# A change to a kernel

A Trainium2 kernel in Tile for eight cores. Each change is traced through the code before it is run; then its result is given, and at the end why.

## The inputs

From the reference program:

~~~python
kernel_name = 'mk_flamingo_gated_d1_seqx_r4_1268f4'
~~~

The reference program's inputs, by name, type and shape, before any split over the cores:

~~~text
x: bfloat16 [32, 112, 256]
ctx_1024: bfloat16 [32, 375, 256]
g_xattn: bfloat16 [1]
g_ffn: bfloat16 [1]
L0_xattn_ln_m_g: bfloat16 [256]
L0_xattn_ln_m_b: bfloat16 [256]
L0_xattn_ln_l_g: bfloat16 [256]
L0_xattn_ln_l_b: bfloat16 [256]
L0_xattn_Wq: bfloat16 [256, 1024]
L0_xattn_Wkv: bfloat16 [256, 2048]
L0_xattn_Wout: bfloat16 [1024, 256]
L0_ffn_gate_w: bfloat16 [256, 8]
L0_ffn_w1: bfloat16 [8, 256, 1024]
L0_ffn_b1: bfloat16 [8, 1024]
L0_ffn_w2: bfloat16 [8, 1024, 256]
L0_ffn_b2: bfloat16 [8, 256]
~~~

## The kernel

This version passes the check below.

~~~python
from contextlib import ExitStack
import concourse.bass as bass
import concourse.tile as tile
from concourse import mybir
F32 = mybir.dt.float32
BF = mybir.dt.bfloat16
U32 = mybir.dt.uint32
ALU = mybir.AluOpType
ACT = mybir.ActivationFunctionType
AX = mybir.AxisListType
PSUM = bass.MemoryType.PSUM
NB, LQ, LC, D = 4, 112, 375, 256
H, DH, INNER = 16, 64, 1024
E, F = 8, 1024
EPS = 1e-5
CORES = ("core_a", "core_b", "hbm")
def input_shard_spec():
    return {"x": (CORES, None, None), "ctx_1024": (CORES, None, None)}
def kernel(tc, ins, outs):
    nc = tc.nc
    x, ctx = ins["x"], ins["ctx_1024"]
    wq, wkv, wout = ins["L0_xattn_Wq"], ins["L0_xattn_Wkv"], ins["L0_xattn_Wout"]
    gate_w, w1, b1, w2, b2 = (ins["L0_ffn_" + k] for k in ("gate_w", "w1", "b1", "w2", "b2"))
    out = outs[0]
    with tc.sbuf_pool(name="const", bufs=1) as cp, ExitStack() as stack, \
            tc.tile_pool(name="psum", bufs=2, space=PSUM) as pp:
        wp = stack.enter_context(tc.sbuf_pool(name="work", bufs=2))
        ctx_sb = [cp.tile([125, 3, D], BF, name=f"ctx{b}") for b in range(NB)]
        x_sb = cp.tile([LQ, NB, D], BF, name="x_sb")
        wkv_sb = cp.tile([128, 2, 2 * INNER], BF, name="wkv_sb")
        wq_sb = cp.tile([128, 2, INNER], BF, name="wq_sb")
        wout_sb = cp.tile([128, 8, D], BF, name="wout_sb")
        lnv = cp.tile([8, 128], BF, name="lnv")
        gg = cp.tile([128, 2], BF, name="gg")
        w1_sb = [cp.tile([128, 2, F], BF, name=f"w1_{e}") for e in range(E)]
        w2_sb = [cp.tile([128, 8, D], BF, name=f"w2_{e}") for e in range(E)]
        gate_sb = cp.tile([128, 2, E], BF, name="gate_sb")
        b1r = cp.tile([64, 128], BF, name="b1r")
        b2_sb = cp.tile([E, D], BF, name="b2_sb")
        wkv_v = wkv[:, :].rearrange("(k p) n -> p k n", p=128)
        nc.sync.dma_start(out=ctx_sb[0][:], in_=ctx[0].rearrange("(c p) d -> p c d", p=125))
        nc.scalar.dma_start(out=x_sb[:], in_=x[:, :, :].rearrange("b p d -> p b d"))
        for i, n in enumerate(("ln_m_g", "ln_m_b", "ln_l_g", "ln_l_b")):
            nc.gpsimd.dma_start(out=lnv[2 * i:2 * i + 2, :],
                                in_=ins["L0_xattn_" + n][:].rearrange("(k p) -> k p", p=128))
        nc.sync.dma_start(out=wkv_sb[:, :, 0:INNER], in_=wkv_v[:, :, 0:INNER])
        nc.scalar.dma_start(out=wq_sb[:], in_=wq[:, :].rearrange("(k p) n -> p k n", p=128))
        nc.sync.dma_start(out=wkv_sb[:, :, INNER:], in_=wkv_v[:, :, INNER:])
        for b in range(1, NB):
            nc.sync.dma_start(out=ctx_sb[b][:], in_=ctx[b].rearrange("(c p) d -> p c d", p=125))
        nc.gpsimd.dma_start(out=gg[:, 0:1], in_=ins["g_xattn"][:].partition_broadcast(128))
        nc.gpsimd.dma_start(out=gg[:, 1:2], in_=ins["g_ffn"][:].partition_broadcast(128))
        nc.sync.dma_start(out=wout_sb[:], in_=wout[:, :].rearrange("(k p) n -> p k n", p=128))
        nc.gpsimd.dma_start(out=gate_sb[:], in_=gate_w[:, :].rearrange("(k p) e -> p k e", p=128))
        nc.gpsimd.dma_start(out=b1r[:], in_=b1[:, :].rearrange("e (f p) -> (e f) p", p=128))
        nc.gpsimd.dma_start(out=b2_sb[:], in_=b2[:, :])
        for e in range(E):
            nc.sync.dma_start(out=w1_sb[e][:], in_=w1[e].rearrange("(k p) n -> p k n", p=128))
            nc.sync.dma_start(out=w2_sb[e][:], in_=w2[e].rearrange("(k p) n -> p k n", p=128))
        ident = cp.tile([128, 128], BF, name="ident")
        nc.gpsimd.memset(ident[:], 1.0)
        nc.gpsimd.affine_select(out=ident[:], in_=ident[:], compare_op=ALU.is_equal, fill=0.0,
                                base=0, pattern=[[-1, 128]], channel_multiplier=1)
        mhalf = cp.tile([128, 4], F32, name="mhalf")
        nc.gpsimd.memset(mhalf[:], -0.5)
        mone = cp.tile([128, 1], F32, name="mone")
        nc.gpsimd.memset(mone[:], -1.0)
        iota8 = cp.tile([128, E], F32, name="iota8")
        nc.gpsimd.iota(iota8[:], pattern=[[1, E]], base=0, channel_multiplier=0,
                       allow_small_or_imprecise_dtypes=True)
        tg = cp.tile([128, 2], F32, name="tg")
        nc.scalar.activation(out=tg[:], in_=gg[:], func=ACT.Tanh)
        lng = cp.tile([128, 8], F32, name="lng")
        ps = pp.tile([128, 8], BF, name="mm", bufs=3)
        nc.tensor.transpose(ps[:], lnv[:], ident[0:8, 0:8])
        nc.vector.tensor_copy(out=lng[:], in_=ps[:])
        b1T = cp.tile([128, 64], F32, name="b1T")
        xT = cp.tile([128, 2, NB * LQ + 16], BF, name="xT")
        nc.gpsimd.memset(xT[:, :, NB * LQ:], 0.0)
        x1 = cp.tile([LQ, NB, D], F32, name="x1")
        wts = cp.tile([LQ, NB, E], F32, name="wts")
        wT = cp.tile([E, NB, LQ], BF, name="wT")
        rec = cp.tile([128, NB * H], F32, name="rec")
        KTa = wp.tile([128, NB, 8, 504], BF, name="KTa", bufs=1)
        QTa = wp.tile([128, NB, 8, LQ], BF, name="QTa", bufs=1)
        Va = wp.tile([125, NB, 4, H, DH + 1], BF, name="Va", bufs=1)
        KT, QT, V = ([t[:, b] for b in range(NB)] for t in (KTa, QTa, Va))
        nc.gpsimd.memset(KTa[:, :, :, 487:504], 0.0)
        nc.gpsimd.memset(Va[:, :, :, :, DH:DH + 1], 1.0)
        KS = [(0, 125), (125, 125), (250, 125), (375, 112)]
        def layer_stats(mv, src, j):
            st = wp.tile([128, 6], F32, name="bnst", bufs=4)
            p = src.shape[0]
            nc.vector.bn_stats(out=st[0:p, :], in_=src)
            nc.vector.bn_aggr(out=mv[0:p, j, :], in_=st[0:p, :])
        xnTs = {}
        def norm(b):
            mv = wp.tile([128, 4, 2], F32, name="mv")
            for c in range(3):
                layer_stats(mv, ctx_sb[b][:, c, :], c)
                yield
            layer_stats(mv, x_sb[:, b, :], 3)
            rs = wp.tile([128, 4], F32, name="rs")
            nc.gpsimd.tensor_scalar(out=rs[0:125, 0:3], in0=mv[0:125, 0:3, 1], scalar1=1.0, scalar2=EPS,
                                    op0=ALU.mult, op1=ALU.add)
            nc.gpsimd.tensor_scalar(out=rs[0:LQ, 3:4], in0=mv[0:LQ, 3:4, 1], scalar1=1.0 + EPS,
                                    scalar2=EPS * EPS, op0=ALU.mult, op1=ALU.add)
            nc.gpsimd.tensor_tensor(out=rs[0:125, 0:3], in0=rs[0:125, 0:3], in1=mhalf[0:125, 0:3], op=ALU.pow)
            nc.gpsimd.tensor_tensor(out=rs[0:LQ, 3:4], in0=rs[0:LQ, 3:4], in1=mhalf[0:LQ, 3:4], op=ALU.pow)
            yield
            xn = wp.tile([125, 4, D], BF, name="xn")
            for c in range(4):
                p = KS[c][1]
                src = ctx_sb[b][:, c, :] if c < 3 else x_sb[:, b, :]
                eng = nc.vector if b == 0 else nc.gpsimd
                eng.tensor_scalar(out=xn[0:p, c, :], in0=src, scalar1=mv[0:p, c, 0:1],
                                  scalar2=rs[0:p, c:c + 1], op0=ALU.subtract, op1=ALU.mult)
            yield
            yield
            pt = pp.tile([128, 2, 4, 128], BF, name="mm", bufs=3)
            for c in range(4):
                p = KS[c][1]
                for k in range(2):
                    nc.tensor.transpose(pt[:, k, c, 0:p], xn[0:p, c, k * 128:(k + 1) * 128], ident[0:p, 0:p])
            xnT = xnTs[b] = wp.tile([128, 2, 487], BF, name="xnT")
            for k in range(2):
                nc.scalar.activation(out=xnT[:, k, 0:LC].rearrange("p (c n) -> p c n", c=3), in_=pt[:, k, 0:3, 0:125],
                                     func=ACT.Identity, scale=lng[:, k:k + 1], bias=lng[:, 2 + k:3 + k])
                nc.vector.tensor_scalar(out=xnT[:, k, LC:487], in0=pt[:, k, 3, 0:LQ], scalar1=lng[:, 4 + k:5 + k],
                                        scalar2=lng[:, 6 + k:7 + k], op0=ALU.mult, op1=ALU.add)
            yield
        def proj_q(b, g):
            pq = pp.tile([128, 4, LQ], F32, name="mm", bufs=3)
            for j in range(4):
                i = 4 * g + j
                for k in range(2):
                    nc.tensor.matmul(pq[:, j, :], lhsT=wq_sb[:, k, i * 128:(i + 1) * 128], rhs=xnTs[b][:, k, LC:487],
                                     start=k == 0, stop=k == 1)
            nc.vector.tensor_copy(out=QT[b][:, 4 * g:4 * g + 4, :], in_=pq[:])
        def proj_k(b, i):
            pk = pp.tile([128, 512], F32, name="mm", bufs=3)
            for k in range(2):
                nc.tensor.matmul(pk[:, 0:487], lhsT=wkv_sb[:, k, i * 128:(i + 1) * 128], rhs=xnTs[b][:, k, :],
                                 start=k == 0, stop=k == 1)
            nc.vector.tensor_copy(out=KT[b][:, i, 0:487], in_=pk[:, 0:487])
        def proj_v(b, u):
            c, n = u // 2, u % 2
            s, p = KS[c]
            pv = pp.tile([128, 512], F32, name="mm", bufs=3)
            for k in range(2):
                nc.tensor.matmul(pv[0:p, :], lhsT=xnTs[b][:, k, s:s + p],
                                 rhs=wkv_sb[:, k, INNER + n * 512:INNER + (n + 1) * 512],
                                 start=k == 0, stop=k == 1)
            nc.scalar.copy(out=V[b][0:p, c, n * 8:(n + 1) * 8, 0:DH],
                           in_=pv[0:p, :].rearrange("p (h d) -> p h d", d=DH))
        def project(b):
            for i in range(8):
                if i % 4 == 0:
                    proj_q(b, i // 4)
                proj_k(b, i)
                proj_v(b, i)
                yield
        PT = [wp.tile([128, 2 * 448 + 16], BF, name=f"PT{i}", bufs=1) for i in range(3)]
        for t in PT:
            nc.gpsimd.memset(t[:, 896:], 0.0)
        osbs, pos = {}, {}
        def scores(b, i):
            psc = pp.tile([128, 2, 512], F32, name="s")
            for c in range(4):
                s, p = KS[c]
                for hh in range(2):
                    r = slice(hh * 64, hh * 64 + 64)
                    nc.tensor.matmul(psc[:, hh, c * LQ:(c + 1) * LQ], lhsT=KT[b][r, i, s:s + 128],
                                     rhs=QT[b][r, i, :], start=True, stop=True)
            nc.scalar.activation(out=PT[i % 3][:, 0:896].rearrange("p (h n) -> p h n", h=2), in_=psc[:, :, 0:448],
                                 func=ACT.Exp, scale=DH ** -0.5)
        def values(b, i):
            if i == 0:
                osbs[b] = wp.tile([LQ, H, DH], BF, name="osb")
            if i % 2 == 0:
                pos[b] = pp.tile([128, 4, DH + 1], F32, name="o", bufs=1)
            po, g = pos[b], i // 2
            for hh in range(2):
                h = 2 * i + hh
                for c in range(4):
                    p = KS[c][1]
                    o = hh * 448 + c * LQ
                    nc.tensor.matmul(po[:, h % 4, :], lhsT=PT[i % 3][0:p, o:o + 128], rhs=V[b][0:p, c, h, :],
                                     start=c == 0, stop=c == 3)
            if i % 2 == 1:
                rc = rec[0:LQ, b * H + 4 * g:b * H + 4 * g + 4]
                nc.vector.reciprocal(out=rc, in_=po[0:LQ, :, DH])
                nc.vector.tensor_tensor(out=osbs[b][:, 4 * g:4 * g + 4, :], in0=po[0:LQ, :, 0:DH],
                                        in1=rc.unsqueeze(2).to_broadcast([LQ, 4, DH]), op=ALU.mult)
        def after(b):
            pt = pp.tile([128, 8, LQ], BF, name="mm", bufs=3)
            of = osbs[b][:].rearrange("p h d -> p (h d)")
            for i in range(8):
                nc.tensor.transpose(pt[:, i, :], of[:, i * 128:(i + 1) * 128], ident[0:LQ, 0:LQ])
            oT = wp.tile([128, 8, LQ], BF, name="oT")
            nc.vector.tensor_copy(out=oT[:], in_=pt[:])
            yield
            pa = pp.tile([128, D], F32, name="mm", bufs=3)
            for i in range(8):
                nc.tensor.matmul(pa[0:LQ, :], lhsT=oT[:, i, :], rhs=wout_sb[:, i, :], start=i == 0, stop=i == 7)
            nc.vector.scalar_tensor_tensor(out=x1[:, b, :], in0=pa[0:LQ, :], scalar=tg[0:LQ, 0:1], in1=x_sb[:, b, :],
                                           op0=ALU.mult, op1=ALU.add)
            mv = wp.tile([128, 1, 2], F32, name="mv2")
            layer_stats(mv, x1[:, b, :], 0)
            rs = wp.tile([128, 1], F32, name="rs2")
            nc.gpsimd.tensor_scalar(out=rs[0:LQ, :], in0=mv[0:LQ, :, 1], scalar1=1.0, scalar2=EPS,
                                    op0=ALU.mult, op1=ALU.add)
            nc.gpsimd.tensor_tensor(out=rs[0:LQ, :], in0=rs[0:LQ, :], in1=mhalf[0:LQ, 0:1], op=ALU.pow)
            yield
            xf = wp.tile([LQ, D], F32, name="xf")
            nc.vector.tensor_scalar(out=xf[:], in0=x1[:, b, :], scalar1=mv[0:LQ, 0, 0:1], scalar2=rs[0:LQ, :],
                                    op0=ALU.subtract, op1=ALU.mult)
            hl = wp.tile([LQ, 2, D], BF, name="hl")
            nc.vector.tensor_copy(out=hl[:, 0, :], in_=xf[:])
            nc.vector.tensor_tensor(out=hl[:, 1, :], in0=xf[:], in1=hl[:, 0, :], op=ALU.subtract)
            yield
            pt = pp.tile([128, 2, 2, LQ], BF, name="mm", bufs=3)
            for j in range(2):
                for k in range(2):
                    nc.tensor.transpose(pt[:, j, k, :], hl[:, j, k * 128:(k + 1) * 128], ident[0:LQ, 0:LQ])
            lo = wp.tile([128, 2, LQ], BF, name="lo")
            nc.vector.tensor_copy(out=xT[:, :, b * LQ:(b + 1) * LQ], in_=pt[:, 0, :, :])
            nc.vector.tensor_copy(out=lo[:], in_=pt[:, 1, :, :])
            yield
            pl = pp.tile([128, E], F32, name="mm", bufs=3)
            n = 0
            for src in (xT[:, :, b * LQ:(b + 1) * LQ], lo[:]):
                for k in range(2):
                    nc.tensor.matmul(pl[0:LQ, :], lhsT=src[:, k, :], rhs=gate_sb[:, k, :], start=n == 0, stop=n == 3)
                    n += 1
            lg = wp.tile([LQ, E], F32, name="lg")
            nc.vector.tensor_copy(out=lg[:], in_=pl[0:LQ, :])
            mx = wp.tile([LQ, 8], F32, name="mx")
            ix = wp.tile([LQ, 8], U32, name="ix")
            ixf = wp.tile([LQ, 2], F32, name="ixf")
            nc.vector.max(out=mx[:], in_=lg[:])
            nc.vector.max_index(out=ix[:], in_max=mx[:], in_values=lg[:])
            nc.vector.tensor_copy(out=ixf[:], in_=ix[:, 0:2])
            wv = wp.tile([LQ, 2], F32, name="wv")
            nc.gpsimd.tensor_tensor(out=wv[:, 1:2], in0=mx[:, 1:2], in1=mx[:, 0:1], op=ALU.subtract)
            yield
            nc.scalar.activation(out=wv[:, 1:2], in_=wv[:, 1:2], func=ACT.Exp)
            nc.gpsimd.tensor_scalar(out=wv[:, 0:1], in0=wv[:, 1:2], scalar1=1.0, scalar2=None, op0=ALU.add)
            nc.gpsimd.tensor_tensor(out=wv[:, 0:1], in0=wv[:, 0:1], in1=mone[0:LQ, :], op=ALU.pow)
            nc.gpsimd.tensor_tensor(out=wv[:, 1:2], in0=wv[:, 1:2], in1=wv[:, 0:1], op=ALU.mult)
            t = wp.tile([LQ, E], F32, name="t8")
            nc.gpsimd.tensor_scalar(out=t[:], in0=iota8[0:LQ, :], scalar1=ixf[:, 0:1], scalar2=wv[:, 0:1],
                                    op0=ALU.is_equal, op1=ALU.mult)
            nc.gpsimd.tensor_scalar(out=wts[:, b, :], in0=iota8[0:LQ, :], scalar1=ixf[:, 1:2], scalar2=wv[:, 1:2],
                                    op0=ALU.is_equal, op1=ALU.mult)
            nc.gpsimd.tensor_tensor(out=wts[:, b, :], in0=wts[:, b, :], in1=t[:], op=ALU.add)
            wb = wp.tile([LQ, E], BF, name="wb")
            nc.gpsimd.tensor_copy(out=wb[:], in_=wts[:, b, :])
            yield
            pw = pp.tile([128, LQ], BF, name="mm", bufs=3)
            nc.tensor.transpose(pw[0:E, :], wb[:], ident[0:LQ, 0:LQ])
            nc.vector.tensor_copy(out=wT[:, b, :], in_=pw[0:E, :])
            yield
        def step(g):
            if g is not None:
                next(g, None)
        def drain(g):
            if g is not None:
                for _ in g:
                    pass
        if True:
            drain(norm(0))
            for i in range(8):
                if i % 4 == 0:
                    proj_q(0, i // 4)
                proj_v(0, i)
                if i == 7:
                    proj_k(0, 0)
            drain(norm(1))
            aft = None
            for b in range(NB):
                prj = project(b + 1) if b + 1 < NB else None
                nrm = norm(b + 2) if b + 2 < NB else None
                for i in range(8):
                    scores(b, i)
                    if b == 0 and i < 7:
                        proj_k(0, i + 1)
                    step(prj)
                    if i:
                        values(b, i - 1)
                    elif b:
                        values(b - 1, 7)
                        aft = after(b - 1)
                    step(nrm)
                    if i:
                        step(aft)
                drain(aft)
                drain(nrm)
                aft = None
            values(NB - 1, 7)
            drain(after(NB - 1))
        stack.close()
        wp = stack.enter_context(tc.sbuf_pool(name="work2", bufs=2, reuse_waits="tile"))
        pb = pp.tile([128, 64], BF, name="mm", bufs=3)
        nc.tensor.transpose(pb[:], b1r[:], ident[0:64, 0:64])
        nc.vector.tensor_copy(out=b1T[:], in_=pb[:])
        acc = cp.tile([LQ, NB, D], F32, name="acc")
        for b in range(NB):
            p2 = pp.tile([128, D], F32, name="mm", bufs=3)
            nc.tensor.matmul(p2[0:LQ, :], lhsT=wT[:, b, :], rhs=b2_sb[:], start=True, stop=True)
            nc.vector.tensor_copy(out=acc[:, b, :], in_=p2[0:LQ, :])
        for e in range(E):
            hT = wp.tile([128, 8, NB * LQ + 16], BF, name="hT")
            nc.gpsimd.memset(hT[:, :, NB * LQ:], 0.0)
            for f in range(8):
                ph = pp.tile([128, 2, 512], F32, name="s")
                for k in range(2):
                    nc.tensor.matmul(ph[:, 0, 0:NB * LQ], lhsT=w1_sb[e][:, k, f * 128:(f + 1) * 128],
                                     rhs=xT[:, k, 0:NB * LQ], start=k == 0, stop=k == 1)
                nc.scalar.activation(out=hT[:, f, 0:NB * LQ], in_=ph[:, 0, 0:NB * LQ], func=ACT.Gelu,
                                     bias=b1T[:, e * 8 + f:e * 8 + f + 1])
            for b in range(NB):
                py = pp.tile([128, D], F32, name="mm", bufs=3)
                for f in range(8):
                    nc.tensor.matmul(py[:], lhsT=hT[:, f, b * LQ:b * LQ + 128], rhs=w2_sb[e][:, f, :],
                                     start=f == 0, stop=f == 7)
                nc.vector.scalar_tensor_tensor(out=acc[:, b, :], in0=py[0:LQ, :], scalar=wts[:, b, e:e + 1],
                                               in1=acc[:, b, :], op0=ALU.mult, op1=ALU.add)
        mine = cp.tile([LQ, NB * D], BF, name="mine")
        every = wp.tile([LQ, 8, NB * D], BF, name="every", bufs=1)
        for b in range(NB):
            nc.vector.scalar_tensor_tensor(out=mine[:, b * D:(b + 1) * D], in0=acc[:, b, :], scalar=tg[0:LQ, 1:2],
                                           in1=x1[:, b, :], op0=ALU.mult, op1=ALU.add)
        with tc.collective(replica_groups=[list(range(8))], shared_outs=[every[:]], sems=1) as cc:
            (recv,) = cc.sems
            cc.remote_dma_broadcast_einops(every[:], mine[:], remote_sem=recv, repeat="R p f -> S p R f")
            cc.wait_inc(recv, 16, acquire=[every[:]])
        nc.sync.dma_start(out=out[:, :, :].rearrange("(r b) p d -> p r b d", r=8),
                          in_=every[:].rearrange("p r (b d) -> p r b d", d=D))
~~~

## The check

Each version is built for the chip and then run in the instruction-level simulator with its race detector on. The run must end, and the outputs must be finite and agree with the reference within bounds. A version can fail by a data race, a semaphore race, a deadlock, NaN or inf, wrong values, a read of memory that it has not written, or a refusal by the build. The simulator fills memory that was never written with NaN and refuses most reads of bytes that still belong to an earlier tile. Tile gives a tile its slot at its first write; tiles of one tag take their slots in the order in which the code first writes them, while other ready work may be reordered; a deadlock over slots is found when the kernel is built.

## Change 1, to the kernel above

~~~diff
--- before.py
+++ after.py
@@ -1,3 +1,4 @@
+import math
 from contextlib import ExitStack
 import concourse.bass as bass
 import concourse.tile as tile
@@ -5,6 +6,7 @@
 F32 = mybir.dt.float32
 BF = mybir.dt.bfloat16
 U32 = mybir.dt.uint32
+I32 = mybir.dt.int32
 ALU = mybir.AluOpType
 ACT = mybir.ActivationFunctionType
 AX = mybir.AxisListType
@@ -13,6 +15,7 @@
 H, DH, INNER = 16, 64, 1024
 E, F = 8, 1024
 EPS = 1e-5
+W = 2 * LQ
 CORES = ("core_a", "core_b", "hbm")
 def input_shard_spec():
     return {"x": (CORES, None, None), "ctx_1024": (CORES, None, None)}
@@ -24,6 +27,7 @@
     out = outs[0]
     with tc.sbuf_pool(name="const", bufs=1) as cp, ExitStack() as stack, \
             tc.tile_pool(name="psum", bufs=2, space=PSUM) as pp:
+        mp = stack.enter_context(tc.sbuf_pool(name="moe", bufs=1))
         wp = stack.enter_context(tc.sbuf_pool(name="work", bufs=2))
         ctx_sb = [cp.tile([125, 3, D], BF, name=f"ctx{b}") for b in range(NB)]
         x_sb = cp.tile([LQ, NB, D], BF, name="x_sb")
@@ -35,8 +39,10 @@
         w1_sb = [cp.tile([128, 2, F], BF, name=f"w1_{e}") for e in range(E)]
         w2_sb = [cp.tile([128, 8, D], BF, name=f"w2_{e}") for e in range(E)]
         gate_sb = cp.tile([128, 2, E], BF, name="gate_sb")
-        b1r = cp.tile([64, 128], BF, name="b1r")
-        b2_sb = cp.tile([E, D], BF, name="b2_sb")
+        b1_sb = cp.tile([128, F], BF, name="b1_sb")
+        nc.gpsimd.memset(b1_sb[:], 0.0)
+        b2_sb = cp.tile([128, D], BF, name="b2_sb")
+        nc.gpsimd.memset(b2_sb[:], 0.0)
         wkv_v = wkv[:, :].rearrange("(k p) n -> p k n", p=128)
         nc.sync.dma_start(out=ctx_sb[0][:], in_=ctx[0].rearrange("(c p) d -> p c d", p=125))
         nc.scalar.dma_start(out=x_sb[:], in_=x[:, :, :].rearrange("b p d -> p b d"))
@@ -52,8 +58,8 @@
         nc.gpsimd.dma_start(out=gg[:, 1:2], in_=ins["g_ffn"][:].partition_broadcast(128))
         nc.sync.dma_start(out=wout_sb[:], in_=wout[:, :].rearrange("(k p) n -> p k n", p=128))
         nc.gpsimd.dma_start(out=gate_sb[:], in_=gate_w[:, :].rearrange("(k p) e -> p k e", p=128))
-        nc.gpsimd.dma_start(out=b1r[:], in_=b1[:, :].rearrange("e (f p) -> (e f) p", p=128))
-        nc.gpsimd.dma_start(out=b2_sb[:], in_=b2[:, :])
+        nc.gpsimd.dma_start(out=b1_sb[0:E, :], in_=b1[:, :])
+        nc.gpsimd.dma_start(out=b2_sb[0:E, :], in_=b2[:, :])
         for e in range(E):
             nc.sync.dma_start(out=w1_sb[e][:], in_=w1[e].rearrange("(k p) n -> p k n", p=128))
             nc.sync.dma_start(out=w2_sb[e][:], in_=w2[e].rearrange("(k p) n -> p k n", p=128))
@@ -74,19 +80,39 @@
         ps = pp.tile([128, 8], BF, name="mm", bufs=3)
         nc.tensor.transpose(ps[:], lnv[:], ident[0:8, 0:8])
         nc.vector.tensor_copy(out=lng[:], in_=ps[:])
-        b1T = cp.tile([128, 64], F32, name="b1T")
-        xT = cp.tile([128, 2, NB * LQ + 16], BF, name="xT")
-        nc.gpsimd.memset(xT[:, :, NB * LQ:], 0.0)
+        iotaW = cp.tile([128, W], BF, name="iotaW")
+        nc.gpsimd.iota(iotaW[:], pattern=[[1, W]], base=1, channel_multiplier=0, allow_small_or_imprecise_dtypes=True)
+        iotaF = cp.tile([128, 2 * W], BF, name="iotaF")
+        nc.gpsimd.iota(iotaF[:], pattern=[[1, 2 * W]], base=-W, channel_multiplier=0,
+                       allow_small_or_imprecise_dtypes=True)
+        ones = cp.tile([LQ, 128], BF, name="ones")
+        nc.gpsimd.memset(ones[:], 1.0)
+        upper = cp.tile([LQ, LQ], BF, name="upper")
+        nc.gpsimd.memset(upper[:], 1.0)
+        nc.gpsimd.affine_select(out=upper[:], in_=upper[:], compare_op=ALU.is_gt, fill=0.0,
+                                base=0, pattern=[[1, LQ]], channel_multiplier=-1)
+        sel = cp.tile([128, E, W], BF, name="sel")
+        nc.gpsimd.memset(sel[:], 1.0)
+        nc.gpsimd.affine_select(out=sel[:], in_=sel[:], compare_op=ALU.is_equal, fill=0.0,
+                                base=0, pattern=[[-1, E], [0, W]], channel_multiplier=1)
+        euler = cp.tile([128, 1], F32, name="euler")
+        nc.gpsimd.memset(euler[:], math.e)
         x1 = cp.tile([LQ, NB, D], F32, name="x1")
-        wts = cp.tile([LQ, NB, E], F32, name="wts")
-        wT = cp.tile([E, NB, LQ], BF, name="wT")
+        hi = cp.tile([128, NB, D], BF, name="hi")
+        nc.gpsimd.memset(hi[:], 0.0)
+        grs = [cp.tile([128, E], F32, name=f"gr{b}") for b in range(NB)]
+        for t in grs:
+            nc.gpsimd.memset(t[:], 0.0)
+        ixf = cp.tile([LQ, NB, 2], F32, name="ixf")
+        wv = cp.tile([LQ, NB, 2], F32, name="wv")
+        mem = cp.tile([LQ, NB, 2, E], BF, name="mem")
         rec = cp.tile([128, NB * H], F32, name="rec")
-        KTa = wp.tile([128, NB, 8, 504], BF, name="KTa", bufs=1)
-        QTa = wp.tile([128, NB, 8, LQ], BF, name="QTa", bufs=1)
-        Va = wp.tile([125, NB, 4, H, DH + 1], BF, name="Va", bufs=1)
-        KT, QT, V = ([t[:, b] for b in range(NB)] for t in (KTa, QTa, Va))
-        nc.gpsimd.memset(KTa[:, :, :, 487:504], 0.0)
-        nc.gpsimd.memset(Va[:, :, :, :, DH:DH + 1], 1.0)
+        KT = [wp.tile([128, 8, 504], BF, name=f"KT{i}", bufs=1) for i in range(2)] * 2
+        QT = [wp.tile([128, 8, LQ], BF, name=f"QT{i}", bufs=1) for i in range(2)] * 2
+        V = [wp.tile([125, 4, H, DH + 1], BF, name=f"V{i}", bufs=1) for i in range(2)] * 2
+        for i in range(2):
+            nc.gpsimd.memset(KT[i][:, :, 487:504], 0.0)
+            nc.gpsimd.memset(V[i][:, :, :, DH:DH + 1], 1.0)
         KS = [(0, 125), (125, 125), (250, 125), (375, 112)]
         def layer_stats(mv, src, j):
             st = wp.tile([128, 6], F32, name="bnst", bufs=4)
@@ -108,7 +134,7 @@
             nc.gpsimd.tensor_tensor(out=rs[0:125, 0:3], in0=rs[0:125, 0:3], in1=mhalf[0:125, 0:3], op=ALU.pow)
             nc.gpsimd.tensor_tensor(out=rs[0:LQ, 3:4], in0=rs[0:LQ, 3:4], in1=mhalf[0:LQ, 3:4], op=ALU.pow)
             yield
-            xn = wp.tile([125, 4, D], BF, name="xn")
+            xn = wp.tile([125, 4, D], BF, name="xn", bufs=1)
             for c in range(4):
                 p = KS[c][1]
                 src = ctx_sb[b][:, c, :] if c < 3 else x_sb[:, b, :]
@@ -122,7 +148,7 @@
                 p = KS[c][1]
                 for k in range(2):
                     nc.tensor.transpose(pt[:, k, c, 0:p], xn[0:p, c, k * 128:(k + 1) * 128], ident[0:p, 0:p])
-            xnT = xnTs[b] = wp.tile([128, 2, 487], BF, name="xnT")
+            xnT = xnTs[b] = wp.tile([128, 2, 487], BF, name=f"xnT{b % 2}", bufs=1)
             for k in range(2):
                 nc.scalar.activation(out=xnT[:, k, 0:LC].rearrange("p (c n) -> p c n", c=3), in_=pt[:, k, 0:3, 0:125],
                                      func=ACT.Identity, scale=lng[:, k:k + 1], bias=lng[:, 2 + k:3 + k])
@@ -197,7 +223,7 @@
             of = osbs[b][:].rearrange("p h d -> p (h d)")
             for i in range(8):
                 nc.tensor.transpose(pt[:, i, :], of[:, i * 128:(i + 1) * 128], ident[0:LQ, 0:LQ])
-            oT = wp.tile([128, 8, LQ], BF, name="oT")
+            oT = wp.tile([128, 8, LQ], BF, name="oT", bufs=1)
             nc.vector.tensor_copy(out=oT[:], in_=pt[:])
             yield
             pa = pp.tile([128, D], F32, name="mm", bufs=3)
@@ -212,55 +238,129 @@
                                     op0=ALU.mult, op1=ALU.add)
             nc.gpsimd.tensor_tensor(out=rs[0:LQ, :], in0=rs[0:LQ, :], in1=mhalf[0:LQ, 0:1], op=ALU.pow)
             yield
-            xf = wp.tile([LQ, D], F32, name="xf")
+            xf = wp.tile([LQ, D], F32, name="xf", bufs=1)
             nc.vector.tensor_scalar(out=xf[:], in0=x1[:, b, :], scalar1=mv[0:LQ, 0, 0:1], scalar2=rs[0:LQ, :],
                                     op0=ALU.subtract, op1=ALU.mult)
-            hl = wp.tile([LQ, 2, D], BF, name="hl")
-            nc.vector.tensor_copy(out=hl[:, 0, :], in_=xf[:])
-            nc.vector.tensor_tensor(out=hl[:, 1, :], in0=xf[:], in1=hl[:, 0, :], op=ALU.subtract)
+            lo = wp.tile([LQ, D], BF, name="lo", bufs=1)
+            nc.vector.tensor_copy(out=hi[0:LQ, b, :], in_=xf[:])
+            nc.vector.tensor_tensor(out=lo[:], in0=xf[:], in1=hi[0:LQ, b, :], op=ALU.subtract)
             yield
             pt = pp.tile([128, 2, 2, LQ], BF, name="mm", bufs=3)
-            for j in range(2):
+            for j, src in enumerate((hi[0:LQ, b, :], lo[:])):
                 for k in range(2):
-                    nc.tensor.transpose(pt[:, j, k, :], hl[:, j, k * 128:(k + 1) * 128], ident[0:LQ, 0:LQ])
-            lo = wp.tile([128, 2, LQ], BF, name="lo")
-            nc.vector.tensor_copy(out=xT[:, :, b * LQ:(b + 1) * LQ], in_=pt[:, 0, :, :])
-            nc.vector.tensor_copy(out=lo[:], in_=pt[:, 1, :, :])
+                    nc.tensor.transpose(pt[:, j, k, :], src[:, k * 128:(k + 1) * 128], ident[0:LQ, 0:LQ])
+            xT = wp.tile([128, 2, 2, LQ], BF, name="xT", bufs=1)
+            nc.vector.tensor_copy(out=xT[:], in_=pt[:])
             yield
             pl = pp.tile([128, E], F32, name="mm", bufs=3)
-            n = 0
-            for src in (xT[:, :, b * LQ:(b + 1) * LQ], lo[:]):
-                for k in range(2):
-                    nc.tensor.matmul(pl[0:LQ, :], lhsT=src[:, k, :], rhs=gate_sb[:, k, :], start=n == 0, stop=n == 3)
-                    n += 1
+            for n in range(4):
+                nc.tensor.matmul(pl[0:LQ, :], lhsT=xT[:, n // 2, n % 2, :], rhs=gate_sb[:, n % 2, :],
+                                 start=n == 0, stop=n == 3)
             lg = wp.tile([LQ, E], F32, name="lg")
             nc.vector.tensor_copy(out=lg[:], in_=pl[0:LQ, :])
             mx = wp.tile([LQ, 8], F32, name="mx")
             ix = wp.tile([LQ, 8], U32, name="ix")
-            ixf = wp.tile([LQ, 2], F32, name="ixf")
             nc.vector.max(out=mx[:], in_=lg[:])
             nc.vector.max_index(out=ix[:], in_max=mx[:], in_values=lg[:])
-            nc.vector.tensor_copy(out=ixf[:], in_=ix[:, 0:2])
-            wv = wp.tile([LQ, 2], F32, name="wv")
-            nc.gpsimd.tensor_tensor(out=wv[:, 1:2], in0=mx[:, 1:2], in1=mx[:, 0:1], op=ALU.subtract)
-            yield
-            nc.scalar.activation(out=wv[:, 1:2], in_=wv[:, 1:2], func=ACT.Exp)
-            nc.gpsimd.tensor_scalar(out=wv[:, 0:1], in0=wv[:, 1:2], scalar1=1.0, scalar2=None, op0=ALU.add)
-            nc.gpsimd.tensor_tensor(out=wv[:, 0:1], in0=wv[:, 0:1], in1=mone[0:LQ, :], op=ALU.pow)
-            nc.gpsimd.tensor_tensor(out=wv[:, 1:2], in0=wv[:, 1:2], in1=wv[:, 0:1], op=ALU.mult)
-            t = wp.tile([LQ, E], F32, name="t8")
-            nc.gpsimd.tensor_scalar(out=t[:], in0=iota8[0:LQ, :], scalar1=ixf[:, 0:1], scalar2=wv[:, 0:1],
-                                    op0=ALU.is_equal, op1=ALU.mult)
-            nc.gpsimd.tensor_scalar(out=wts[:, b, :], in0=iota8[0:LQ, :], scalar1=ixf[:, 1:2], scalar2=wv[:, 1:2],
-                                    op0=ALU.is_equal, op1=ALU.mult)
-            nc.gpsimd.tensor_tensor(out=wts[:, b, :], in0=wts[:, b, :], in1=t[:], op=ALU.add)
-            wb = wp.tile([LQ, E], BF, name="wb")
-            nc.gpsimd.tensor_copy(out=wb[:], in_=wts[:, b, :])
-            yield
-            pw = pp.tile([128, LQ], BF, name="mm", bufs=3)
-            nc.tensor.transpose(pw[0:E, :], wb[:], ident[0:LQ, 0:LQ])
-            nc.vector.tensor_copy(out=wT[:, b, :], in_=pw[0:E, :])
-            yield
+            nc.vector.tensor_copy(out=ixf[:, b, :], in_=ix[:, 0:2])
+            w0, w1_ = wv[:, b, 0:1], wv[:, b, 1:2]
+            nc.gpsimd.tensor_tensor(out=w1_, in0=mx[:, 1:2], in1=mx[:, 0:1], op=ALU.subtract)
+            nc.gpsimd.tensor_tensor(out=w1_, in0=euler[0:LQ, :], in1=w1_, op=ALU.pow)
+            nc.gpsimd.tensor_scalar(out=w0, in0=w1_, scalar1=1.0, scalar2=None, op0=ALU.add)
+            nc.gpsimd.tensor_tensor(out=w0, in0=w0, in1=mone[0:LQ, :], op=ALU.pow)
+            nc.gpsimd.tensor_tensor(out=w1_, in0=w1_, in1=w0, op=ALU.mult)
+            yield
+            t = wp.tile([LQ, 2, E], BF, name="t8")
+            nc.vector.tensor_scalar(out=t[:, 0, :], in0=iota8[0:LQ, :], scalar1=ixf[:, b, 0:1], scalar2=None,
+                                    op0=ALU.is_equal)
+            nc.vector.tensor_scalar(out=t[:, 1, :], in0=iota8[0:LQ, :], scalar1=ixf[:, b, 0:1],
+                                    scalar2=-2.0 if b % 2 else 0.0, op0=ALU.is_gt, op1=ALU.add)
+            nc.vector.scalar_tensor_tensor(out=mem[:, b, 0, :], in0=iota8[0:LQ, :], scalar=ixf[:, b, 1:2],
+                                           in1=t[:, 0, :], op0=ALU.is_equal, op1=ALU.add)
+            nc.vector.scalar_tensor_tensor(out=mem[:, b, 1, :], in0=iota8[0:LQ, :], scalar=ixf[:, b, 1:2],
+                                           in1=t[:, 1, :], op0=ALU.is_gt, op1=ALU.add)
+            yield
+        yrs = [mp.tile([128, 2, 256], BF, name=f"yr{i}") for i in range(2)]
+        for t in yrs:
+            nc.gpsimd.memset(t[:], 0.0)
+        shapes, starts, xgs, CTs = {}, {}, {}, {}
+        PE, SC, VE = nc.tensor, nc.scalar, nc.vector
+        ENG = mybir.EngineType
+        def route(g):
+            b0, b1_ = 2 * g, 2 * g + 1
+            pr = pp.tile([128, 3, 2, E], F32, name="mm", bufs=3)
+            for r, b in enumerate((b0, b1_)):
+                terms = [(upper, b, 0, slice(0, 1)), (upper, b, 0, slice(1, 2))]
+                if r:
+                    terms += [(ones, b0, 0, slice(0, 1)), (ones, b0, 0, slice(1, 2))]
+                terms += [(ones, b0, 1, slice(1, 2)), (ones, b1_, 1, slice(1, 2))]
+                for c in range(2):
+                    mine_ = [t for t in terms if t[3].start == c]
+                    for n, (st, bb, j, _) in enumerate(mine_):
+                        nc.tensor.matmul(pr[0:LQ, r, c, :], lhsT=st[:, 0:LQ], rhs=mem[:, bb, j, :],
+                                         start=n == 0, stop=n == len(mine_) - 1)
+            nc.tensor.matmul(pr[:, 2, :, :], lhsT=ones[:], rhs=mem[:, b0, :, :], start=True, stop=False)
+            nc.tensor.matmul(pr[:, 2, :, :], lhsT=ones[:], rhs=mem[:, b1_, :, :], start=False, stop=True)
+            cs = mp.tile([1, 2, E], I32, name="cs")
+            nc.vector.tensor_scalar(out=cs[:, 0, :], in0=pr[0:1, 2, 0, :], scalar1=1.0, scalar2=float(W),
+                                    op0=ALU.max, op1=ALU.min)
+            nc.vector.tensor_scalar(out=cs[:, 1, :], in0=pr[0:1, 2, 1, :], scalar1=float(W), scalar2=float(2 * W),
+                                    op0=ALU.add, op1=ALU.min)
+            pos = mp.tile([LQ, 2, 2], F32, name="pos")
+            junk = mp.tile([LQ, E], F32, name="junk")
+            for r, b in enumerate((b0, b1_)):
+                nc.vector.scalar_tensor_tensor(out=grs[b][0:LQ, :], in0=pr[0:LQ, r, 0, :], scalar=1.0, in1=mem[:, b, 0, :],
+                                               op0=ALU.add, op1=ALU.mult)
+            yield
+            for r, b in enumerate((b0, b1_)):
+                for j in range(2):
+                    nc.vector.scalar_tensor_tensor(out=junk[:], in0=iota8[0:LQ, :], scalar=ixf[:, b, j:j + 1],
+                                                   in1=pr[0:LQ, r, 1, :], op0=ALU.is_equal, op1=ALU.mult,
+                                                   accum_out=pos[:, r, j:j + 1])
+            G = mp.tile([128, 2, E, W], BF, name="G")
+            for r in range(2):
+                for e in range(E):
+                    nc.vector.tensor_scalar(out=G[:, r, e, :], in0=iotaW[:], scalar1=grs[2 * g + r][:, e:e + 1],
+                                            scalar2=None, op0=ALU.is_equal)
+                yield
+            _, vals = nc.values_load_multi_w_load_instructions(
+                cs[0:1, 0, :], engines=[ENG.PE, ENG.Activation, ENG.DVE], min_val=1, max_val=W,
+                skip_runtime_bounds_check_because="clamped on the vector engine")
+            _, starts[g] = nc.values_load_multi_w_load_instructions(
+                cs[0:1, 1, :], engines=[ENG.DVE], min_val=0, max_val=2 * W, skip_runtime_bounds_check_because="clamped on the vector engine")
+            sh = shapes[g] = []
+            for e in range(E):
+                regs = [q.shape_register(8 * g + e) for q in (PE, SC, VE)]
+                PE.move_shape([regs[0]], [[(1, vals[e])]])
+                SC.move_shape([regs[1]], [[(256, 4), (1, vals[e])]])
+                VE.move_shape([regs[2]], [[(256, 2), (1, vals[e])]])
+                sh.append(regs)
+            yield
+            xg = xgs[g] = mp.tile([128, E, 2, 256], BF, name="xg", bufs=2)
+            for e in range(E):
+                px = pp.tile([128, 2, 256], F32, name="mm", bufs=3)
+                for k in range(2):
+                    for r, b in enumerate((b0, b1_)):
+                        nc.tensor.matmul(px[:, k, 0:W].shape_from_register(sh[e][0]),
+                                         lhsT=hi[:, b, k * 128:(k + 1) * 128],
+                                         rhs=G[:, r, e, :].shape_from_register(sh[e][0]), start=r == 0, stop=r == 1)
+                nc.vector.tensor_copy(out=xg[:, e, :, 0:W].shape_from_register(sh[e][2]),
+                                      in_=px[:, :, 0:W].shape_from_register(sh[e][2]))
+                if e % 4 == 3:
+                    yield
+            CT = CTs[g] = mp.tile([LQ, 2, 4, LQ], BF, name="CT", bufs=2)
+            for r, b in enumerate((b0, b1_)):
+                ga = mp.tile([LQ, 2, 2 * W], BF, name="ga")
+                for j in range(2):
+                    nc.vector.tensor_scalar(out=ga[:, j, :], in0=iotaF[0:LQ, :], scalar1=pos[:, r, j:j + 1],
+                                            scalar2=wv[:, b, j:j + 1], op0=ALU.is_equal, op1=ALU.mult)
+                gw = mp.tile([LQ, 2 * W], BF, name="gw")
+                nc.vector.tensor_tensor(out=gw[:], in0=ga[:, 0, :], in1=ga[:, 1, :], op=ALU.add)
+                pc = pp.tile([128, 4, LQ], BF, name="mm", bufs=3)
+                for c in range(4):
+                    nc.tensor.transpose(pc[0:LQ, c, :], gw[:, c * LQ:(c + 1) * LQ], ident[0:LQ, 0:LQ])
+                nc.vector.tensor_copy(out=CT[:, r, :, :], in_=pc[0:LQ, :, :])
+                yield
         def step(g):
             if g is not None:
                 next(g, None)
@@ -277,7 +377,7 @@
                 if i == 7:
                     proj_k(0, 0)
             drain(norm(1))
-            aft = None
+            aft = pre = None
             for b in range(NB):
                 prj = project(b + 1) if b + 1 < NB else None
                 nrm = norm(b + 2) if b + 2 < NB else None
@@ -294,43 +394,85 @@
                     step(nrm)
                     if i:
                         step(aft)
+                        if b == 3:
+                            step(pre)
                 drain(aft)
                 drain(nrm)
+                if b == 2:
+                    pre = route(0)
                 aft = None
             values(NB - 1, 7)
-            drain(after(NB - 1))
+            drain(pre)
+            aft = after(NB - 1)
+        mine = cp.tile([LQ, NB * D], BF, name="mine")
+        def ffn1(g, e):
+            sh = shapes[g][e]
+            hT = mp.tile([128, 8, 256], BF, name="hT", bufs=2)
+            for q in range(2):
+                ph = pp.tile([128, 4, 256], F32, name="s")
+                for i in range(4):
+                    f = 4 * q + i
+                    fs = slice(f * 128, (f + 1) * 128)
+                    o = ph[:, i, 0:W].shape_from_register(sh[0])
+                    for k in range(2):
+                        nc.tensor.matmul(o, lhsT=w1_sb[e][:, k, fs],
+                                         rhs=xgs[g][:, e, k, 0:W].shape_from_register(sh[0]), start=k == 0, stop=False)
+                    nc.tensor.matmul(o, lhsT=b1_sb[:, fs], rhs=sel[:, e, :].shape_from_register(sh[0]),
+                                     start=False, stop=True)
+                nc.scalar.activation(out=hT[:, 4 * q:4 * q + 4, 0:W].shape_from_register(sh[1]),
+                                     in_=ph[:, :, 0:W].shape_from_register(sh[1]), func=ACT.Gelu)
+            return hT
+        def ffn2(g, e, hT, yT):
+            sh = shapes[g][e]
+            py = pp.tile([128, 2, 256], F32, name="mm", bufs=3)
+            for d in range(2):
+                ds_ = slice(d * 128, (d + 1) * 128)
+                o = py[:, d, 0:W].shape_from_register(sh[0])
+                for f in range(8):
+                    nc.tensor.matmul(o, lhsT=w2_sb[e][:, f, ds_], rhs=hT[:, f, 0:W].shape_from_register(sh[0]),
+                                     start=f == 0, stop=False)
+                nc.tensor.matmul(o, lhsT=b2_sb[:, ds_], rhs=sel[:, e, :].shape_from_register(sh[0]),
+                                 start=False, stop=True)
+            yr = yrs[e % 2]
+            nc.vector.tensor_copy(out=yr[:, :, 0:W].shape_from_register(sh[2]),
+                                  in_=py[:, :, 0:W].shape_from_register(sh[2]))
+            nc.vector.tensor_copy(out=yT[:, :, bass.ds(starts[g][e], W)], in_=yr[:, :, 0:W])
+        def experts(g):
+            yT = mp.tile([128, 2, 3 * W], BF, name="yT", bufs=1)
+            prev = None
+            for e in range(E):
+                hT = ffn1(g, e)
+                if prev is not None:
+                    ffn2(g, e - 1, prev, yT)
+                prev = hT
+                yield
+            ffn2(g, E - 1, prev, yT)
+            pt = pp.tile([128, 4, 2, 128], BF, name="mm", bufs=3)
+            for c in range(4):
+                for d in range(2):
+                    nc.tensor.transpose(pt[0:LQ, c, d, :], yT[:, d, c * LQ:(c + 1) * LQ], ident[:])
+            ys = mp.tile([LQ, 4, D], BF, name="ys")
+            nc.vector.tensor_copy(out=ys[:, 0:2, :], in_=pt[0:LQ, 0:2, :, :].rearrange("p c d n -> p c (d n)"))
+            nc.scalar.copy(out=ys[:, 2:4, :], in_=pt[0:LQ, 2:4, :, :].rearrange("p c d n -> p c (d n)"))
+            for r in range(2):
+                b = 2 * g + r
+                po = pp.tile([128, D], F32, name="mm", bufs=3)
+                for c in range(4):
+                    nc.tensor.matmul(po[0:LQ, :], lhsT=CTs[g][:, r, c, :], rhs=ys[:, c, :], start=c == 0, stop=c == 3)
+                nc.vector.scalar_tensor_tensor(out=mine[:, b * D:(b + 1) * D], in0=po[0:LQ, :], scalar=tg[0:LQ, 1:2],
+                                               in1=x1[:, b, :], op0=ALU.mult, op1=ALU.add)
+            yield
+        ex = experts(0)
+        for _ in range(9):
+            step(aft)
+            step(ex)
+        drain(aft)
+        drain(ex)
+        drain(route(1))
+        drain(experts(1))
         stack.close()
         wp = stack.enter_context(tc.sbuf_pool(name="work2", bufs=2, reuse_waits="tile"))
-        pb = pp.tile([128, 64], BF, name="mm", bufs=3)
-        nc.tensor.transpose(pb[:], b1r[:], ident[0:64, 0:64])
-        nc.vector.tensor_copy(out=b1T[:], in_=pb[:])
-        acc = cp.tile([LQ, NB, D], F32, name="acc")
-        for b in range(NB):
-            p2 = pp.tile([128, D], F32, name="mm", bufs=3)
-            nc.tensor.matmul(p2[0:LQ, :], lhsT=wT[:, b, :], rhs=b2_sb[:], start=True, stop=True)
-            nc.vector.tensor_copy(out=acc[:, b, :], in_=p2[0:LQ, :])
-        for e in range(E):
-            hT = wp.tile([128, 8, NB * LQ + 16], BF, name="hT")
-            nc.gpsimd.memset(hT[:, :, NB * LQ:], 0.0)
-            for f in range(8):
-                ph = pp.tile([128, 2, 512], F32, name="s")
-                for k in range(2):
-                    nc.tensor.matmul(ph[:, 0, 0:NB * LQ], lhsT=w1_sb[e][:, k, f * 128:(f + 1) * 128],
-                                     rhs=xT[:, k, 0:NB * LQ], start=k == 0, stop=k == 1)
-                nc.scalar.activation(out=hT[:, f, 0:NB * LQ], in_=ph[:, 0, 0:NB * LQ], func=ACT.Gelu,
-                                     bias=b1T[:, e * 8 + f:e * 8 + f + 1])
-            for b in range(NB):
-                py = pp.tile([128, D], F32, name="mm", bufs=3)
-                for f in range(8):
-                    nc.tensor.matmul(py[:], lhsT=hT[:, f, b * LQ:b * LQ + 128], rhs=w2_sb[e][:, f, :],
-                                     start=f == 0, stop=f == 7)
-                nc.vector.scalar_tensor_tensor(out=acc[:, b, :], in0=py[0:LQ, :], scalar=wts[:, b, e:e + 1],
-                                               in1=acc[:, b, :], op0=ALU.mult, op1=ALU.add)
-        mine = cp.tile([LQ, NB * D], BF, name="mine")
         every = wp.tile([LQ, 8, NB * D], BF, name="every", bufs=1)
-        for b in range(NB):
-            nc.vector.scalar_tensor_tensor(out=mine[:, b * D:(b + 1) * D], in0=acc[:, b, :], scalar=tg[0:LQ, 1:2],
-                                           in1=x1[:, b, :], op0=ALU.mult, op1=ALU.add)
         with tc.collective(replica_groups=[list(range(8))], shared_outs=[every[:]], sems=1) as cc:
             (recv,) = cc.sems
             cc.remote_dma_broadcast_einops(every[:], mine[:], remote_sem=recv, repeat="R p f -> S p R f")
~~~

### Trace

1. Hunks, in order.
 - Header: adds `math`, `I32` and `W = 2 * LQ` = 224.
 - Pools: new SBUF pool `mp`, opened before `wp`.
 - Biases: `b1r` and the small `b2_sb` become zeroed 128-row `b1_sb` and `b2_sb`, with rows 0:8 loaded.
 - Constants: `iotaW`, `iotaF`, `ones`, `upper`, `sel`, `euler`, `hi`, `grs`, `ixf`, `wv`, `mem`.
 - `KT`, `QT`, `V`: two tiles each, shared by b and b+2.
 - Tags `xn`, `xnT{b%2}`, `oT`, `xf`, `lo`, `xT` go to bufs=1.
 - `after`: softmax moves to GpSimd `pow`, and membership tables replace `wts`/`wT`.
 - New `route` (ranks, one-hot `G`, registers, gathered `xg`, combine matrix `CT`).
 - New `ffn1`, `ffn2`, `experts`, run per pair of batches; the dense FFN goes.

2. V sharing. At b=1, i=0 `step(prj)` runs `proj_v(2, 0)`, which writes `V[2]`, the same tile as `V[0]`; only afterwards comes `values(b - 1, 7)`. Is live data overwritten? `proj_v(2, 0)` has u=0, so c=0, n=0: heads 0:8. `values(0, 7)` reads h=14 and 15. The bytes are disjoint. The next write, u=1 (heads 8:16), comes at i=1, after `values(0, 7)` in program order. The ones column is memset once per tile, and `proj_v` writes only `0:DH`. At b=2 the same holds with `V[1]`. Closed.

3. KT and QT sharing. `proj_k(2, 0)` at b=1 follows `scores(0, 7)`, the last reader of `KT[0]`. Columns 487:504 stay zero. Closed.

4. `xnT0` with one slot. At b=0 `norm(2)` takes a new tile of that tag while `proj_k(0, i + 1)` still reads `xnTs[0]`. `norm` yields three times in the stats, once after `rs`, once after `xn`, once bare; the seventh step, at i=6, writes the new tile. In trip i=6 `proj_k(0, 7)` stands before `step(nrm)`. The last reader is thus issued first and the slot can be released: neither deadlock nor stale read. For `xnT1`, `project(1)` has taken all eight steps in b=0 before `norm(3)` starts.

5. Membership numbers. `mem[...,0,:]` is (e==ix0)+(e==ix1), 0 or 1. `mem[...,1,:]` is (e>ix0)+(e>ix1), less 2 for odd b. Summed over 224 tokens, the second gives offset(e) - 224. `upper[k,m]` is 1 where m>k, so the matmul counts earlier tokens; r=1 adds `ones` over b0. Ranks are 0..223, and `grs` is rank+1 where member, else 0. `iotaW` is 1..224, so zero never matches. Integers below 256 in magnitude are exact in BF. Position is rank + offset - 224, within -224..223, exactly the range of `iotaF`.

6. Rows 112:128. `hi` and `grs` are memset whole, so in `px` the K=128 contraction has zeros there; `G` is written on 128 partitions from `iotaW` and `grs`. `b1_sb` and `b2_sb` are zero below row 8, and `sel` is one only where partition equals e, so the bias matmul adds exactly expert e's bias. No unwritten operand.

7. Register shapes. `cs` counts are clamped to 1..224, starts to 0..448. The ACT shape `[(256, 4), (1, n)]` fits `ph[128,4,256]` and four rows of `hT[128,8,256]`; the DVE shape `[(256, 2), (1, n)]` fits `px`, `py`, `xg[:, e]` and `yr`, all with pitch 256. The PE shape is n columns. Each reader uses the same n as its writer: xg, hT, px, py and ph are read only where written. `yr[:, :, 0:W]` is read in full, and was memset.

8. `yT` coverage. Does the transpose read unwritten columns of 0:448? Expert e writes [start, start+224); counts are at most 224 because the two experts of a token differ, so the next start falls within or right at the end. The last start is at least 224, so column 447 is reached. The largest start, 448, ends at 672 = 3*W. Stale tails are overwritten by the next expert, in order on DVE with tracked writes to one tile; tails past 448 are not read. Closed by `yT = mp.tile([128, 2, 3 * W]`.

9. PSUM. `s` is 4 KiB times 2 (4 banks), `mm` 3 banks, `o` 1: 8. `px`, `py` and the final `pt` are 2 KiB each. The Trainium skill's PSUM page says a `first_mm` clears bits over the bank, not data; in `ph`, `px`, `py` and `pr` every group finishes before the next begins in its bank, so no partial sum is cut. `pr` lives over one yield with at most one other `mm` tile from `aft`, out of three slots. The DVE and ACT copies out of `pt` in one bank are ordered by Tile.

10. Slots in `mp`. `hT` has 2: `ffn1(e)` takes one while e-1 is held; `ffn2(e-1)` is issued before `ffn1(e+1)`. `G`, `ga`, `gw`, `ys`, `yT`, `cs` are rewritten only after their readers in code order. `xg` and `CT` have two for g=0, 1.

11. SBUF bytes per partition.
 - const: ctx 6144, x 2048, wkv 8192, wq 4096, wout 4096, lnv 256, w1+w2 65536, b1 2048, b2 512, ident 256, iotaW 448, iotaF 896, ones 256, upper 224, sel 3584, x1 4096, hi 2048, grs 128, mem 128, rec 256, mine 2048, ten small at 32 (320): 107616.
 - moe: yr 2048, cs 64, pos+junk 64, G 7168, xg 16384, CT 3584, ga 1792, gw 896, hT 8192, yT 2688, ys 2048: 44928.
 - work: KT 16128, QT 3584, V 16640, stats 256, xn 2048, xnT 3904, PT 5472, osb 4096, oT 1792, mv2/rs2 128, xf 1024, lo 512, xT 896, lg/mx/ix/t8 256: 56736.
 Total 209280, against the about 208 KiB that the Trainium skill's SBUF page leaves. It fits by about 3,500 bytes. `every` (16384) comes after `stack.close()` frees both pools.

12. Order of generators. `route(0)` is created after b=2, when `after(0)` and `after(1)` are drained; `experts(0)` starts after `drain(pre)`; `route(1)` after `drain(aft)`, where aft is `after(3)`. `shapes`, `starts`, `xgs`, `CTs` exist before use. `pos` in `route` is local, so `values` keeps the dictionary.

13. Operand legality. GpSimd touches only SBUF. The `scalar_tensor_tensor` lines with PSUM have one PSUM tensor each. `pos` and `junk` are F32, so `accum_out` is not low precision; a sum over one nonzero term gives the position, though the Trainium skill does not say how that builder combines. Shape-register ids run to 15 and DVE holds some 32 values; limits are not printed. BF weights in `CT` round by under half a percent, scaled by `tanh`.

14. Weighing: no step found a failure. The riskiest new access is the shared V tile read by `values(b - 1, 7)` after `proj_v(b + 1, 0)`, closed by `n * 8:(n + 1) * 8` with n=0. Remaining risk is the space margin of about 3,500 bytes and builder limits on registers. The forecast is a pass.

Verdict before the run: it passes the check (chance of passing: 77 in 100).

### Result

The version passed the check.

## Why change 1 passed

A near version read memory that it had not written, or went out of bounds:

~~~text
concourse.bass_interp.WorkerFailure: Worker process crashed during simulation: 1 (exit code 1), 2 (exit code 1), 3 (exit code 1), 4 (exit code 1), 5 (exit code 1), 6 (exit code 1), 7 (exit code 1), 8 (exit code 1)
Worker 1 raised RuntimeError: Attempt to read data for psum tensor mm_1902 (id: 155) accessed memory that's potentially conflicting with
- mm_1283 (line 167, id: 119)
- mm_1808 (line 356, id: 148)
~~~

From that version to this one:

~~~diff
--- before.py
+++ after.py
@@ -149,5 +149,5 @@
                 for k in range(2):
                     nc.tensor.transpose(pt[:, k, c, 0:p], xn[0:p, c, k * 128:(k + 1) * 128], ident[0:p, 0:p])
-            xnT = xnTs[b] = wp.tile([128, 2, 487], BF, name=f"xnT{b}", bufs=1)
+            xnT = xnTs[b] = wp.tile([128, 2, 487], BF, name=f"xnT{b % 2}", bufs=1)
             for k in range(2):
                 nc.scalar.activation(out=xnT[:, k, 0:LC].rearrange("p (c n) -> p c n", c=3), in_=pt[:, k, 0:3, 0:125],
@@ -281,4 +281,7 @@
                                            in1=t[:, 1, :], op0=ALU.is_gt, op1=ALU.add)
             yield
+        yrs = [mp.tile([128, 2, 256], BF, name=f"yr{i}") for i in range(2)]
+        for t in yrs:
+            nc.gpsimd.memset(t[:], 0.0)
         shapes, starts, xgs, CTs = {}, {}, {}, {}
         PE, SC, VE = nc.tensor, nc.scalar, nc.vector
@@ -431,5 +434,8 @@
                 nc.tensor.matmul(o, lhsT=b2_sb[:, ds_], rhs=sel[:, e, :].shape_from_register(sh[0]),
                                  start=False, stop=True)
-            nc.vector.tensor_copy(out=yT[:, :, bass.ds(starts[g][e], W)], in_=py[:, :, 0:W])
+            yr = yrs[e % 2]
+            nc.vector.tensor_copy(out=yr[:, :, 0:W].shape_from_register(sh[2]),
+                                  in_=py[:, :, 0:W].shape_from_register(sh[2]))
+            nc.vector.tensor_copy(out=yT[:, :, bass.ds(starts[g][e], W)], in_=yr[:, :, 0:W])
         def experts(g):
             yT = mp.tile([128, 2, 3 * W], BF, name="yT", bufs=1)
~~~

The place most likely to break is the copy of an expert's result out of PSUM.
In `ffn2` the matmuls write `py[:, d, 0:W].shape_from_register(sh[0])`, that is only that expert's n columns, n between 1 and 224.
The scatter into `yT` takes a fixed `W` = 224 columns, so its source must be defined over all 224.
The kernel takes n columns from `py` with `shape_from_register(sh[2])` into `yr`, then reads `yr[:, :, 0:W]` from SBUF. `nc.gpsimd.memset(t[:], 0.0)` wrote every column first.

The near version copied `py[:, :, 0:W]` straight into `yT`.
With n below 224 it read columns which still held earlier tiles of tag `mm`. The message reports that for `mm_1902` against `mm_1283` and `mm_1808`. It does not name the instruction, but the fixed-width read of `py` is the only PSUM read that the diff changes, and the version with that change passed; the other register-shaped `mm` tile, `px`, is read under the same n.
The deciding rule is the check's: the simulator refuses most reads of bytes that still belong to an earlier tile, and this copy's read of `py` is one of them.

The surplus columns do no harm to values. The next expert's start lies at or before the end of the valid ones, and the last expert's surplus lies from column 448 on, which no transpose reads.

On a chip. No chip run of this version is shown, and a pass in the simulator leaves that open.

The trace in hindsight. Step 7 decided it: it pairs each register-shaped reader with its writer and notes that `yr` "was memset". Step 8 adds why the surplus columns are harmless. The recount of step 11 gives 107616 + 44928 + 56736 = 209280, leaving about 3,500 of about 212,800. Four `xnT` tiles beside `yrs` would need 3904 more, which is more than is left and likely explains the `xnT{b % 2}` hunk; not run. Step 14 names the shared V tile as riskiest, while the near run failed at the copy step 7 closes. Step 13's "some 32 values" rested on limits not printed; the pass settles that doubt, the space margin and `accum_out` for this build and check.

To carry over. When matmuls write a register-sized part of a PSUM tile, check that each read of that tile uses the same count, and that any fixed-width read goes to a buffer written in full beforehand.
